# A change to a kernel

A Trainium2 kernel in Tile for eight cores. Each change is traced through the code before it is run; then its result is given, and at the end why.

## The inputs

From the reference program:

~~~python
kernel_name = 'mk_macaron_d1_jaxref_r4_a535d3'
~~~

The reference program's inputs, by name, type and shape, before any split over the cores:

~~~text
L0_attn_x: bfloat16 [1, 4096, 256]
L0_attn_WQ: bfloat16 [16, 16, 256]
L0_attn_WK: bfloat16 [16, 16, 256]
L0_attn_WV: bfloat16 [16, 16, 256]
L0_attn_WO: bfloat16 [16, 256, 16]
L0_ffn_W_exp: bfloat16 [256, 1024]
L0_ffn_b_exp: bfloat16 [1024]
L0_ffn_up_weights: bfloat16 [10, 512, 2, 2]
L0_ffn_up_bias: bfloat16 [1024]
L0_ffn_down_weights: bfloat16 [10, 512, 2, 2]
L0_ffn_W_con: bfloat16 [1024, 256]
L0_ffn_b_con: bfloat16 [256]
L0_ffn_down_bias: bfloat16 [256]
~~~

## The kernel

This version passes the check below.

~~~python
import numpy as np
import ml_dtypes
from concourse import mybir
import concourse.bass as bass
BF = mybir.dt.bfloat16
F32 = mybir.dt.float32
AF = mybir.ActivationFunctionType
ALU = mybir.AluOpType
SAFE = 57600.0
GROUP = [list(range(8))]
ALL8 = ("core_a", "core_b", "hbm")
EPS = 1e-5
def input_shard_spec():
    return {
        "L0_ffn_W_exp": (None, ALL8),
        "L0_ffn_b_exp": (ALL8,),
        "L0_ffn_up_bias": (ALL8,),
    }
def _bf(a):
    return np.ascontiguousarray(a).astype(ml_dtypes.bfloat16)
def _tables():
    p = np.arange(64)
    i = np.arange(128)
    rep = np.zeros((64, 14, 128), np.float32)
    for k in range(7):
        for ik in range(2):
            rep[:, 2 * k + ik, :] = ((p[:, None] >> k) == (i[None, :] >> (k + 1))) & (((i[None, :] >> k) & 1) == ik)
    msk = np.zeros((64, 128), np.float32)
    off = 0
    for k in range(7):
        s = 1 << k
        msk[:, off:off + s] = (p[:, None] & (s - 1)) == np.arange(s)[None, :]
        off += s
    fold = np.concatenate([rep.reshape(64, -1), msk], axis=1)
    ident = np.eye(128, dtype=np.float32)
    hmask = ((i[:, None] // 16) == np.arange(8)[None, :]).astype(np.float32)
    gen = np.concatenate([ident, hmask], axis=1)
    r = np.arange(128)
    causal = np.zeros((8, 128, 16), np.float32)
    sel = np.zeros((8, 128, 8), np.float32)
    for c in range(8):
        causal[c] = r[:, None] <= (16 * c + np.arange(16))[None, :]
        sel[c, :, c] = 1.0
    core = np.concatenate([causal, sel], axis=2)
    e16 = np.zeros((16, 8, 128), np.float32)
    for b in range(8):
        e16[b, b, :] = 1.0
        e16[8 + b, b, :] = 1.0
    past = np.zeros((8, 128, 8, 128), np.float32)
    p8, u16 = r // 16, r % 16
    for c in range(8):
        for t in range(8):
            past[c, :, t, :] = np.where((t < p8)[:, None] | ((t == p8)[:, None] & (r[None, :] <= (16 * c + u16)[:, None])), 0.0, -1e30)
    return _bf(fold), _bf(gen), _bf(core), _bf(e16.reshape(16, 1024)), _bf(past.reshape(8, 128, 1024))
def _zero_fill(eng, ap):
    eng.memset(ap, 0.0)
def kernel(tc, ins, outs):
    nc = tc.nc
    v, s, g, pe = nc.vector, nc.scalar, nc.gpsimd, nc.tensor
    ET = mybir.EngineType
    x = ins["L0_attn_x"]
    out = outs[0]
    t_fold, t_gen, t_core, t_e16, t_past = _tables()
    d_past = nc.inline_tensor(t_past, name="c_past")
    d_fold = nc.inline_tensor(t_fold, name="c_fold")
    d_gen = nc.inline_tensor(t_gen, name="c_gen")
    d_core = nc.inline_tensor(t_core, name="c_core")
    d_e16 = nc.inline_tensor(t_e16, name="c_esel")
    pid = nc.partition_id()
    with (
        tc.sbuf_pool(name="w", bufs=1) as wp,
        tc.sbuf_pool(name="a", bufs=2) as ap,
        tc.psum_pool(name="ps", bufs=2) as pp,
    ):
        def big():
            return pp.tile([128, 1536], F32, name="psS", tag="S", bufs=2)
        def misc(dt=F32, tag="m"):
            return pp.tile([128, 512 if dt == F32 else 1024], dt, name="psM", tag=tag, bufs=1)
        def bcast(dst, src, pat="R p f -> S p R f", **kw):
            return (dst, src, pat, kw)
        def gather(*items):
            with tc.collective(replica_groups=GROUP, shared_outs=[d[:] for d, _, _, _ in items], sems=len(items)) as cc:
                incs = [cc.remote_dma_broadcast_einops(d[:], sr, remote_sem=r, repeat=pat, **kw)
                        for r, (d, sr, pat, kw) in zip(cc.sems, items)]
                for r, inc, (d, _, _, _) in zip(cc.sems, incs, items):
                    cc.wait_inc(r, inc, acquire=[d[:]])
        wlo = wp.tile([64, 2, 7, 4], BF, name="wlo")
        for ud, nm in enumerate(("up", "down")):
            srcv = ins[f"L0_ffn_{nm}_weights"][0:7].rearrange("k (c p) a b -> c p k (a b)", c=8)
            nc.sync.dma_start(out=wlo[:, ud, :, :], in_=srcv[bass.ds(pid, 1)].rearrange("o p k e -> (o p) k e"))
        fold = wp.tile([64, 15 * 128], BF, name="fold", tag="r3")
        s.dma_start(out=fold[:], in_=d_fold[:, :])
        gen = wp.tile([128, 136], BF, name="gen")
        g.dma_start(out=gen[:], in_=d_gen[:, :])
        ident = gen[:, 0:128]
        hmask = gen[:, 128:136]
        wexp = wp.tile([128, 2, 128], BF, name="wexp")
        s.dma_start(out=wexp[:], in_=ins["L0_ffn_W_exp"][:, :].rearrange("(h p) i -> p h i", p=128))
        wexpT = wp.tile([128, 258], BF, name="wexpT")
        g.dma_start(out=wexpT[:, 256:257], in_=ins["L0_ffn_b_exp"][:].unsqueeze(1))
        whi = wp.tile([128, 2, 12, 4], BF, name="whi")
        for ud, nm in enumerate(("up", "down")):
            srcv = ins[f"L0_ffn_{nm}_weights"][7:10].rearrange("k (n p) a b -> p (k n) (a b)", p=128)
            g.dma_start(out=whi[:, ud, :, :], in_=srcv)
        core = wp.tile([128, 24], BF, name="core")
        nc.sync.dma_start(out=core[:], in_=d_core[bass.ds(pid, 1)].rearrange("o p f -> (o p) f"))
        causal = core[:, 0:16]
        sel = core[:, 16:24]
        xt = wp.tile([128, 4, 256], BF, name="xt")
        xv = x[0].rearrange("(i t c u) d -> i t c u d", i=4, t=8, c=8, u=16)
        for i in range(4):
            nc.sync.dma_start(out=xt[:, i, :], in_=xv[i, :, bass.ds(pid, 1), :, :])
        wcon = wp.tile([128, 8, 256], BF, name="wcon", tag="r0")
        g.dma_start(out=wcon[:], in_=ins["L0_ffn_W_con"][:, :].rearrange("(b p) n -> p b n", p=128))
        ub = wp.tile([128, 1], BF, name="ub")
        g.dma_start(out=ub[:], in_=ins["L0_ffn_up_bias"][:].unsqueeze(1))
        wqkv = wp.tile([128, 3, 2, 256], BF, name="wqkv", tag="r4")
        for j, nm in enumerate(("WQ", "WK", "WV")):
            nc.sync.dma_start(out=wqkv[:, j, :, :], in_=ins[f"L0_attn_{nm}"].rearrange("h k d -> (h k) d").rearrange("(m p) d -> p m d", p=128))
        brow = wp.tile([2, 256], BF, name="brow")
        nc.sync.dma_start(out=brow[0:1, :], in_=ins["L0_ffn_b_con"][:].unsqueeze(0))
        nc.sync.dma_start(out=brow[1:2, :], in_=ins["L0_ffn_down_bias"][:].unsqueeze(0))
        esel = wp.tile([16, 1024], BF, name="esel")
        nc.sync.dma_start(out=esel[:], in_=d_e16[:, :])
        won = wp.tile([128, 2, 16, 16], BF, name="won", tag="r6")
        for m in range(2):
            nc.sync.dma_start(out=won[:, m, :, :], in_=ins["L0_attn_WO"][:, 128 * m:128 * (m + 1), :].rearrange("h p v -> p h v"))
        wup = wp.tile([128, 8, 260], BF, name="wup")
        wdn = wp.tile([128, 8, 256], BF, name="wdn")
        bias16 = wp.tile([16, 128], BF, name="bias16")
        ones8 = wp.tile([8, 128], BF, name="ones8")
        ones2 = ones8[0:2, :]
        sq = [wp.tile([128, 4, 128], BF, name=f"sq{i}") for i in range(4)]
        nm = wp.tile([8, 4, 4], F32, name="nm")
        flag = wp.tile([128, 1], mybir.dt.int32, name="flag")
        expo = wp.tile([128, 4], F32, name="expo")
        hmf = wp.tile([128, 8], F32, name="hmf")
        wT = wp.tile([128, 3, 2, 256], BF, name="wT")
        woT = wp.tile([128, 2, 256], BF, name="woT")
        pdg = [wp.tile([128, 16, 128], BF, name=f"pdg{t}") for t in range(8)]
        x1 = [wp.tile([128, 256], F32, name=f"x1_{i}") for i in range(4)]
        x2 = [wp.tile([128, 256], F32, name=f"x2_{i}") for i in range(4)]
        qm = [wp.tile([128, 2, 8, 128], BF, name=f"qm{i}") for i in range(4)]
        kraw = [wp.tile([128, 8, 256], BF, name=f"kraw{i}") for i in range(4)]
        kall = [wp.tile([128, 2, 8, 128], BF, name=f"kall{i}") for i in range(4)]
        vall = [wp.tile([128, 8, 272], BF, name=f"vall{i}") for i in range(4)]
        xnT1 = [wp.tile([128, 2, 128], BF, name=f"xnT1_{i}") for i in range(4)]
        gT1 = [wp.tile([128, 8, 128], BF, name=f"gT1_{i}") for i in range(4)]
        vl = [wp.tile([128, 16, 17], BF, name=f"vl{i}") for i in range(2)]
        def stats(src, mv):
            st = ap.tile([128, 6], F32, name="st", tag="st")
            v.bn_stats(st[:], src)
            v.bn_aggr(mv, st[:])
        def rstd_of(var, n):
            rs = ap.tile([128, n], F32, name="rs", tag="rs")
            ve = ap.tile([128, n], F32, name="ve", tag="ve")
            v.tensor_scalar(ve[:], var, EPS, None, op0=ALU.add)
            g.tensor_tensor(rs[:], ve[:], expo[:, 0:n], op=ALU.pow)
            return rs
        def norm(src, mean, rs):
            xn = ap.tile([128, 256], BF, name="xn", tag="xn")
            v.tensor_scalar(xn[:], src, mean, rs, op0=ALU.subtract, op1=ALU.mult)
            return xn
        def transp(xn, p):
            for h in range(2):
                pe.transpose(p[:, 128 * h:128 * (h + 1)], xn[:, 128 * h:128 * (h + 1)], ident)
        def two(p):
            return p[:, 0:256].rearrange("p (a b) -> p a b", a=2)
        def up_bank(xnT, ph, q, b0, b1, bias=True):
            for b in range(b0, b1):
                for h in range(2):
                    pe.matmul(ph[:, 128 * b:128 * (b + 1)], lhsT=wup[:, 4 * q + b, 128 * h:128 * (h + 1)], rhs=xnT[:, h, :],
                              start=(b == 0 and h == 0), stop=(not bias and b == 3 and h == 1), skip_group_check=True)
            if b1 == 4 and bias:
                pe.matmul(ph[:, 0:512], lhsT=bias16[:], rhs=esel[:, 512 * q:512 * (q + 1)], start=False, stop=True, skip_group_check=True)
        def down(gT, py, b0=0, b1=8):
            if b0 == 0:
                pe.matmul(py, lhsT=ones2, rhs=brow[:], start=True, stop=False)
            for b in range(b0, b1):
                pe.matmul(py, lhsT=gT[:, b, :], rhs=wdn[:, b, :], start=False, stop=(b == 7))
        wsrc = wp.tile([128, 128], BF, name="wsrc")
        def warm(ps, n):
            for _ in range(n):
                pe.matmul(ps[:, 1024:1152], lhsT=wsrc[:], rhs=wsrc[:], start=True, stop=True, skip_group_check=True)
        with tc.manual_schedule(engines={ET.PE, ET.Activation, ET.DVE, ET.Pool}):
            v.memset(wsrc[:], 1.0)
            idle = big()
            warm(idle, 30)
            s.preload_act_table(AF.Gelu)
            v.memset(ones8[:], 1.0)
            v.memset(expo[:], -0.5)
            for k in range(2):
                v.memset(vl[k][:, :, 16:17], 1.0)
            yT = wp.tile([128, 258], BF, name="yT")
            v.memset(yT[:, 257:258], 0.0)
            wul = wp.tile([128, 260], BF, name="wul")
            v.memset(wul[:, 258:260], 0.0)
            v.tensor_copy(hmf[:], hmask)
            pt = misc(BF)
            for h in range(2):
                pe.transpose(pt[:, 128 * h:128 * (h + 1)], wexp[:, h, :], ident)
            s.copy(wexpT[:, 0:256], pt[:, 0:256])
            mlo = [wp.tile([128, 128], BF, name=f"mlo{u}") for u in range(2)]
            mch = [wp.tile([128, 128], F32, name=f"mch{u}") for u in range(2)]
            mbase = 15 * 128 - 128
            def lowmat(u, fps, between=None):
                off = 0
                offs = []
                for k in range(7):
                    S = 1 << k
                    xk = wp.tile([64, S, 4], BF, name=f"xk{u}{k}")
                    v.tensor_tensor(xk[:], fold[:, mbase + S - 1:mbase + 2 * S - 1].unsqueeze(2).broadcast_to([64, S, 4]),
                                    wlo[:, u, k, :].unsqueeze(1).broadcast_to([64, S, 4]), op=ALU.mult)
                    xf = xk[:].rearrange("p b (e i) -> p (b e) i", i=2)
                    for ik in range(2):
                        pe.matmul(fps[:, off:off + 2 * S], lhsT=fold[:, (2 * k + ik) * 128:(2 * k + ik + 1) * 128],
                                  rhs=xf[:, :, ik], start=(ik == 0), stop=(ik == 1))
                    if k < 5:
                        warm(idle, 1)
                    offs.append(off)
                    off += 2 * S
                if between:
                    between()
                cur, nxt = mch
                v.tensor_copy(cur[:, 0:2], fps[:, 0:2])
                for k in range(1, 7):
                    S = 1 << k
                    f = fps[:, offs[k]:offs[k] + 2 * S].rearrange("p (l e) -> p e l", e=2)
                    dst = (mlo[u] if k == 6 else nxt)[:, 0:2 * S].rearrange("p (e l) -> p e l", e=2)
                    v.tensor_tensor(dst, f, cur[:, 0:S].unsqueeze(1).broadcast_to([128, 2, S]), op=ALU.mult)
                    cur, nxt = nxt, cur
            lowmat(0, misc(tag="acc"))
            warm(idle, 24)
            h7 = whi[:, :, 0:4, :].rearrange("p u n (e i) -> p u n e i", e=2)
            h8 = whi[:, :, 4:8, :].rearrange("p u n (e i) -> p u n e i", e=2)
            h9 = whi[:, :, 8:12, :].rearrange("p u n (e i) -> p u n e i", e=2)
            chi = wp.tile([128, 2, 8, 8], F32, name="chi")
            c78 = wp.tile([128, 2, 8, 4], F32, name="c78")
            def chipath(u):
                for i9 in range(2):
                    for i8 in range(2):
                        c0 = 2 * i8 + 4 * i9
                        o = c78[:, u, c0:c0 + 2, :].rearrange("p i (b a) -> p i b a", b=2)
                        w7 = h7[:, u, i8 + 2 * i9, :, :].rearrange("p a i -> p i a").unsqueeze(2).broadcast_to([128, 2, 2, 2])
                        w8 = h8[:, u, 2 * i9:2 * i9 + 2, :, i8].rearrange("p a b -> p b a").unsqueeze(1).broadcast_to([128, 2, 2, 2])
                        g.tensor_tensor(o, w7, w8, op=ALU.mult)
                for i9 in range(2):
                    for j9 in range(2):
                        o = chi[:, u, 4 * i9:4 * i9 + 4, 4 * j9:4 * j9 + 4]
                        w9 = h9[:, u, :, j9, i9].unsqueeze(1).broadcast_to([128, 4, 4])
                        g.tensor_tensor(o, c78[:, u, 4 * i9:4 * i9 + 4, :], w9, op=ALU.mult)
            tmpc = wp.tile([128, 2, 8, 8], F32, name="tmpc")
            cown = wp.tile([128, 2, 8], F32, name="cown")
            selu = sel.unsqueeze(1).broadcast_to([128, 8, 8])
            def own(u):
                src = chi[:, u, :, :] if u == 0 else chi[:, u, :, :].rearrange("p a b -> p b a")
                v.tensor_tensor(tmpc[:, u, :, :], src, selu, op=ALU.mult)
                v.tensor_reduce(cown[:, u, :], tmpc[:, u, :, :], axis=mybir.AxisListType.X, op=ALU.add)
            chipath(0)
            for t in range(1, 5):
                _zero_fill(g, pdg[t][:, :, 0:16 * t])
            py = misc()
            pe.matmul(py[:, 0:257], lhsT=mlo[0][:], rhs=wexpT[:, 0:257], start=True, stop=True)
            warm(idle, 16)
            mv1 = wp.tile([128, 4, 2], F32, name="mv1")
            stats(xt[:, 0, :], mv1[:, 0, :])
            v.tensor_copy(yT[:, 0:257], py[:, 0:257])
            yall = wp.tile([128, 8, 258], BF, name="yall", tag="r1")
            gather(bcast(yall, yT[:]))
            own(0)
            diag = wp.tile([128, 8, 128], BF, name="diag", tag="r5")
            for c in range(8):
                s.activation(diag[:, c, :], ident, AF.Copy, scale=cown[:, 0, c:c + 1])
            chipath(1)
            _zero_fill(g, pdg[5][:, :, 0:80])
            lowmat(1, misc(tag="acc"), lambda: (stats(xt[:, 1, :], mv1[:, 1, :]), stats(xt[:, 2, :], mv1[:, 2, :])))
            warm(idle, 36)
            own(1)
            stats(xt[:, 3, :], mv1[:, 3, :])
            rs1 = rstd_of(mv1[:, :, 1], 4)
            pu = misc(tag="acc")
            pbi = misc()
            for c in range(8):
                pe.matmul(pbi[:, 0:1], lhsT=diag[:, c, :], rhs=yall[:, c, 256:257], start=(c == 0), stop=(c == 7))
            for h in range(2):
                for c in range(8):
                    pe.matmul(pu[:, 128 * h:128 * (h + 1)], lhsT=yall[:, c, 128 * h:128 * (h + 1)], rhs=diag[:, c, :], start=(c == 0), stop=(c == 7))
            bsum = wp.tile([128, 1], F32, name="bsum")
            v.tensor_tensor(bsum[:], pbi[:, 0:1], ub[:], op=ALU.add)
            v.tensor_copy(wul[:, 256:257], bsum[:])
            v.tensor_tensor(wul[:, 257:258], bsum[:], wul[:, 256:257], op=ALU.subtract)
            s.copy(wul[:, 0:256], pu[:, 0:256])
            gather(bcast(wup, wul[:]))
            pln = pp.tile([128, 3072], BF, name="psL", tag="S", bufs=2)
            def ln1_norm(i0):
                return [norm(xt[:, i, :], mv1[:, i, 0:1], rs1[:, i:i + 1]) for i in range(i0, i0 + 2)]
            def ln1_T(i0, xs):
                for i, xn in enumerate(xs):
                    for h in range(2):
                        o = 256 * (i0 + i) + 128 * h
                        pe.transpose(pln[:, o:o + 128], xn[:, 128 * h:128 * (h + 1)], ident)
            def ln1_copy(i0):
                for i in range(i0, i0 + 2):
                    v.tensor_copy(xnT1[i][:], pln[:, 256 * i:256 * (i + 1)].rearrange("p (a b) -> p a b", a=2))
            xs = ln1_norm(0)
            pd = misc(BF)
            pe.transpose(pd[:, 0:128], mlo[1][:], ident)
            mdT = wp.tile([128, 128], BF, name="mdT")
            v.tensor_copy(mdT[:], pd[:, 0:128])
            ln1_T(0, xs)
            warm(idle, 6)
            mdl = wp.tile([128, 8, 128], BF, name="mdl")
            for c in range(8):
                if c % 2:
                    s.activation(mdl[:, c, :], mdT[:], AF.Copy, scale=cown[:, 1, c:c + 1])
                else:
                    v.tensor_scalar(mdl[:, c, :], mdT[:], cown[:, 1, c:c + 1], None, op0=ALU.mult)
            pw = misc(tag="acc")
            for c in range(8):
                pe.matmul(pw[:, 0:256], lhsT=mdl[:, c, :], rhs=wcon[:, c, :], start=(c == 0), stop=(c == 7))
            wdl = wp.tile([128, 256], BF, name="wdl")
            s.copy(wdl[:], pw[:, 0:256])
            gather(bcast(wdn, wdl[:]))
            ln1_copy(0)
            xs = ln1_norm(2)
            ln1_T(2, xs)
            warm(idle, 8)
            bcol = wp.tile([128, 2, 8], BF, name="bcol")
            v.tensor_copy(bcol[:], wup[:, :, 256:258].rearrange("p b e -> p e b"))
            for t in range(6, 8):
                _zero_fill(g, pdg[t][:, :, 0:16 * t])
            def wtrans(j, tag):
                pq = misc(BF, tag=tag)
                for dh in range(2):
                    for m in range(2):
                        pe.transpose(pq[:, 256 * dh + 128 * m:256 * dh + 128 * (m + 1)], wqkv[:, j, m, 128 * dh:128 * (dh + 1)], ident)
                s.copy(wT[:, j, :, :], pq[:, 0:512].rearrange("p (a b) -> p a b", a=2))
            ln1_copy(2)
            bfull = wp.tile([128, 8], F32, name="bfull")
            v.tensor_tensor(bfull[:], wup[:, :, 256], wup[:, :, 257], op=ALU.add)
            def up_gelu(i):
                ph = big()
                for q in range(2):
                    up_bank(xnT1[i], ph[:, 512 * q:512 * (q + 1)], q, 0, 4)
                    yield
                s.activation(gT1[i][:], ph[:, 0:1024].rearrange("p (a b) -> p a b", a=8), AF.Gelu)
                yield
            pb = misc(BF)
            pe.transpose(pb[0:16, 0:128], bcol[:].rearrange("p e b -> p (e b)"), ident)
            v.tensor_copy(bias16[:], pb[0:16, 0:128])
            ug = [up_gelu(i) for i in range(4)]
            for _ in range(3):
                next(ug[0])
            wtrans(1, "acc")
            def qkv(i, tags=("m", "m")):
                py = misc(tag=tags[0])
                down(gT1[i], py[:, 0:256], 0, 3)
                yield
                down(gT1[i], py[:, 0:256], 3, 6)
                yield
                down(gT1[i], py[:, 0:256], 6, 8)
                v.scalar_tensor_tensor(x1[i][:], py[:, 0:256], 0.5, xt[:, i, :], op0=ALU.mult, op1=ALU.add)
                mv = ap.tile([128, 2], F32, name="mv", tag="mv")
                stats(x1[i][:], mv[:])
                rs = rstd_of(mv[:, 1:2], 1)
                xn = norm(x1[i][:], mv[:, 0:1], rs[:, 0:1])
                for _ in range(4 if i == 1 else 3):
                    yield
                p = misc(BF, tag=tags[1])
                transp(xn, p)
                xnT = ap.tile([128, 2, 128], BF, name="xnT2", tag="xnT2")
                v.tensor_copy(xnT[:], two(p))
                yield
                keep = []
                def squares():
                    g.tensor_tensor(sq[i][:, 0:2, :], keep[0][:], keep[0][:], op=ALU.mult)
                    g.tensor_tensor(sq[i][:, 2:4, :], kl[:].rearrange("p (a b) -> p a b", a=2), kl[:].rearrange("p (a b) -> p a b", a=2), op=ALU.mult)
                def qpart():
                    pq = misc(tag=tags[0])
                    for m in range(2):
                        for h in range(2):
                            pe.matmul(pq[:, 128 * m:128 * (m + 1)], lhsT=wT[:, 0, h, 128 * m:128 * (m + 1)], rhs=xnT[:, h, :], start=(h == 0), stop=(h == 1))
                    ql = ap.tile([128, 2, 128], BF, name="ql", tag="ql")
                    v.tensor_copy(ql[:], two(pq))
                    keep.append(ql)
                    for h in range(8):
                        (g if i == 0 and h > 5 else v).tensor_scalar(qm[i][:, :, h, :], ql[:], hmf[:, h:h + 1], None, op0=ALU.mult)
                if i > 0:
                    qpart()
                    yield
                kl = ap.tile([128, 256], BF, name="kl", tag="kl")
                pk = misc(tag=tags[0])
                for m in range(2):
                    for h in range(2):
                        pe.matmul(pk[:, 128 * m:128 * (m + 1)], lhsT=wT[:, 1, h, 128 * m:128 * (m + 1)], rhs=xnT[:, h, :], start=(h == 0), stop=(h == 1))
                v.tensor_copy(kl[:], pk[:, 0:256])
                yield
                pv = misc(tag=tags[1])
                for h in range(2):
                    pe.matmul(pv[:, 0:256], lhsT=xnT[:, h, :], rhs=wT[:, 2, h, :], start=(h == 0), stop=(h == 1))
                vli = vl[i % 2]
                (s.copy if i == 0 else v.tensor_copy)(vli[:, :, 0:16], pv[:, 0:256].rearrange("p (a b) -> p a b", a=16))
                gather(bcast(kraw[i], kl[:]),
                       bcast(vall[i], vli[:].rearrange("p a b -> p (a b)"), "R (t u) f -> S (R u) t f", sizes=dict(t=8, u=16)))
                if i > 0:
                    squares()
                yield
                if i == 0:
                    qpart()
                    squares()
            def place_k(i):
                for m in range(2):
                    v.tensor_copy(kall[i][:, m, :, :].rearrange("p t (r u) -> p t r u", r=8),
                                  kraw[i][:, :, 128 * m:128 * (m + 1)].rearrange("p r (t u) -> p t r u", t=8))
            def run(gen_, n=99):
                for _ in range(n):
                    if next(gen_, 0) == 0:
                        break
            q0 = qkv(0, ("m", "acc"))
            q1 = qkv(1)
            next(ug[1])
            run(q0, 3)
            run(ug[1])
            wtrans(2, "m")
            wtrans(0, "acc")
            run(ug[2])
            run(q0)
            run(ug[3])
            s.preload_act_table(AF.Exp)
            place_k(0)
            run(q1, 3)
        def norms(i):
            pn = misc()
            pe.matmul(pn[0:8, 0:512], lhsT=hmask, rhs=sq[i][:].rearrange("p a b -> p (a b)"), start=True, stop=True)
            v.tensor_reduce(nm[:, i, :], pn[0:8, 0:512].rearrange("p (j f) -> p j f", j=4), axis=mybir.AxisListType.X, op=ALU.max)
            yield
        def verdict():
            nmx = wp.tile([8, 4], F32, name="nmx")
            v.tensor_reduce(nmx[:], nm[:].rearrange("p i j -> p j i"), axis=mybir.AxisListType.X, op=ALU.max)
            nall = wp.tile([8, 8, 4], F32, name="nall")
            gather(bcast(nall, nmx[:]))
            nch = wp.tile([8, 4], F32, name="nch")
            v.tensor_reduce(nch[:], nall[:].rearrange("p r j -> p j r"), axis=mybir.AxisListType.X, op=ALU.max)
            prod = wp.tile([8, 2], F32, name="prod")
            v.tensor_tensor(prod[:], nch[:, 0:2], nch[:, 2:4], op=ALU.mult)
            ok = wp.tile([8, 2], BF, name="ok")
            v.tensor_scalar(ok[:], prod[:], SAFE, None, op0=ALU.is_le)
            for _ in range(6):
                yield
            pn = misc()
            pe.matmul(pn[:, 0:2], lhsT=ones8[:], rhs=ok[:], start=True, stop=True)
            cnt = wp.tile([128, 1], F32, name="cnt")
            v.tensor_reduce(cnt[:], pn[:, 0:2], axis=mybir.AxisListType.X, op=ALU.add)
            v.tensor_scalar(flag[:], cnt[:], 15.5, None, op0=ALU.is_lt)
            yield
        def wo_rows():
            pq = misc(BF)
            for hh in range(2):
                for m in range(2):
                    pe.transpose(pq[:, 256 * hh + 128 * m:256 * hh + 128 * (m + 1)], won[:, m, 8 * hh:8 * (hh + 1), :].rearrange("p a b -> p (a b)"), ident)
            v.tensor_copy(woT[:], pq[:, 0:512].rearrange("p (a b) -> p a b", a=2))
            yield
        def units_of(i):
            quads = [(T, qd) for T in range(8 * i) for qd in range(4)]
            full = [("f", i, quads[k:k + 3]) for k in range(0, len(quads), 3)]
            dg = []
            for tt in range(7, -1, -1):
                if 128 - 16 * tt > 64:
                    dg += [("d", i, tt, 0), ("d", i, tt, 1)]
                else:
                    dg += [("d", i, tt, 2)]
            return full + dg
        units = [u for i in range(4) for u in units_of(i)]
        last_of = {}
        first_of = {}
        for a, u in enumerate(units):
            last_of[u[1]] = a
            first_of.setdefault(u[1], a)
        def score(u):
            ps = big()
            i = u[1]
            if u[0] == "f":
                for b, (T, qd) in enumerate(u[2]):
                    m, j = qd // 2, qd % 2
                    pe.matmul(ps[:, 512 * b:512 * (b + 1)], lhsT=kall[T // 8][:, m, T % 8, :], rhs=qm[i][:, m, 4 * j:4 * j + 4, :], start=True, stop=True)
            else:
                tt, mm = u[2], u[3]
                lo = 16 * tt
                n = 128 - lo
                for j in range(2):
                    if mm < 2:
                        pe.matmul(ps[:, 512 * j:512 * j + 4 * n], lhsT=kall[i][:, mm, tt, :], rhs=qm[i][:, mm, 4 * j:4 * j + 4, lo:128], start=True, stop=True)
                    else:
                        pe.matmul(ps[:, 512 * j:512 * j + 8 * n], lhsT=kall[i][:, j, tt, :], rhs=qm[i][:, j, :, lo:128], start=True, stop=True)
            return ps
        def expo_of(u, ps):
            i = u[1]
            if u[0] == "f":
                nb = len(u[2])
                pt = ap.tile([128, 12, 128], BF, name="pt", tag="pt", bufs=3)
                s.activation(pt[:, 0:4 * nb, :], ps[:, 0:512 * nb].rearrange("p (a b) -> p a b", b=128), AF.Exp, scale=0.25)
                return [(T, 4 * qd + a, pt[:, 4 * b + a, :]) for b, (T, qd) in enumerate(u[2]) for a in range(4)]
            tt, mm = u[2], u[3]
            lo = 16 * tt
            n = 128 - lo
            pd = pdg[tt]
            h0, nh = (8 * mm, 8) if mm < 2 else (0, 16)
            src = ps[:, 0:1024].rearrange("p (j f) -> p j f", j=2)[:, :, 0:nh // 2 * n].rearrange("p j (a b) -> p j a b", b=n)
            s.activation(pd[:, h0:h0 + nh, lo:128].rearrange("p (j a) b -> p j a b", j=2), src, AF.Exp, scale=0.25)
            v.tensor_tensor(pd[:, h0:h0 + nh, lo:lo + 16], pd[:, h0:h0 + nh, lo:lo + 16], causal.unsqueeze(1).broadcast_to([128, nh, 16]), op=ALU.mult)
            return [(8 * i + tt, h, pd[:, h, :]) for h in range(h0, h0 + nh)]
        accs = {}
        def weigh(a, items):
            i = units[a][1]
            st = a == first_of[i]
            if st:
                accs[i] = misc(tag="acc")
            for k, (T, h, p) in enumerate(items):
                pe.matmul(accs[i][:, 17 * h:17 * h + 17], lhsT=p, rhs=vall[T // 8][:, T % 8, 17 * h:17 * h + 17],
                          start=(st and k == 0), stop=(a == last_of[i] and k == len(items) - 1), skip_group_check=True)
        def normalize(i):
            accv = accs[i][:, 0:272].rearrange("p (a b) -> p a b", a=16)
            rec = ap.tile([128, 16], F32, name="rec", tag="rec")
            v.reciprocal(rec[:], accv[:, :, 16])
            at = ap.tile([128, 16, 16], BF, name="at", tag="at")
            v.tensor_tensor(at[:], accv[:, :, 0:16], rec[:].unsqueeze(2).broadcast_to([128, 16, 16]), op=ALU.mult)
            return at
        hpre = [wp.tile([128, 1024], F32, name=f"hpre{i}", tag=f"r{i}") for i in range(3)]
        xnT3 = [wp.tile([128, 2, 128], BF, name=f"xnT3_{i}") for i in range(4)]
        def post(i, at):
            p = misc(BF)
            transp(at[:].rearrange("p a b -> p (a b)"), p)
            aT = ap.tile([128, 2, 128], BF, name="aT", tag="aT")
            v.tensor_copy(aT[:], two(p))
            yield
            po = misc()
            for h in range(2):
                pe.matmul(po[:, 0:256], lhsT=aT[:, h, :], rhs=woT[:, h, :], start=(h == 0), stop=(h == 1))
            v.tensor_tensor(x2[i][:], po[:, 0:256], x1[i][:], op=ALU.add)
            yield from second_half(i, i < 3)
        def second_half(i, spread):
            mv = ap.tile([128, 2], F32, name="mv", tag="mv")
            stats(x2[i][:], mv[:])
            rs = rstd_of(mv[:, 1:2], 1)
            xn = norm(x2[i][:], mv[:, 0:1], rs[:, 0:1])
            yield
            yield
            p = misc(BF)
            transp(xn, p)
            v.tensor_copy(xnT3[i][:], two(p))
            yield
            if spread:
                for q in range(2):
                    ph = misc()
                    for b in range(4):
                        up_bank(xnT3[i], ph[:, :], q, b, b + 1, False)
                        if b < 3:
                            yield
                    v.tensor_tensor(hpre[i][:, 512 * q:512 * (q + 1)].rearrange("p (b f) -> p b f", b=4), ph[:, :].rearrange("p (b f) -> p b f", b=4),
                                    bfull[:, 4 * q:4 * q + 4].unsqueeze(2).broadcast_to([128, 4, 128]), op=ALU.add)
                    yield
        og = [wp.tile([128, 8, 256], BF, name=f"og{i}") for i in range(4)]
        def attend_max(i, past):
            nb = 2 * (i + 1)
            at = ap.tile([128, 16, 16], BF, name="ats", tag="ats", bufs=1)
            for m in range(2):
                with tc.For_i(0, 8) as h:
                    def scores(kb):
                        c, t0 = kb // 2, 4 * (kb % 2)
                        ps = misc()
                        pe.matmul(ps[:, 0:512], lhsT=qm[i][:].rearrange("p m h q -> p (m h q)")[:, bass.ds(h * 128 + 1024 * m, 128)],
                                  rhs=kall[c][:, m, t0:t0 + 4, :], start=True, stop=True)
                        if c < i:
                            return ps[:, 0:512]
                        sm = wp.tile([128, 512], F32, name="sm", tag="r4")
                        v.tensor_tensor(sm[:], ps[:, 0:512], past[:, 128 * t0:128 * t0 + 512], op=ALU.add)
                        return sm[:]
                    mx = ap.tile([128, 8], F32, name="mx", tag="mx", bufs=1)
                    for kb in range(nb):
                        v.tensor_reduce(mx[:, kb:kb + 1], scores(kb), axis=mybir.AxisListType.X, op=ALU.max)
                    nmax = ap.tile([128, 2], F32, name="nmax", tag="nmax", bufs=1)
                    v.tensor_reduce(nmax[:, 0:1], mx[:, 0:nb], axis=mybir.AxisListType.X, op=ALU.max)
                    v.tensor_scalar(nmax[:, 1:2], nmax[:, 0:1], -0.25, None, op0=ALU.mult)
                    o = ap.tile([128, 17], F32, name="o", tag="o", bufs=1)
                    v.memset(o[:], 0.0)
                    for kb in range(nb):
                        c, t0 = kb // 2, 4 * (kb % 2)
                        pb_ = wp.tile([128, 512], BF, name="pb", tag="r5")
                        s.activation(pb_[:], scores(kb), AF.Exp, scale=0.25, bias=nmax[:, 1:2])
                        pT = misc(BF)
                        for t in range(4):
                            pe.transpose(pT[:, 128 * t:128 * (t + 1)], pb_[:, 128 * t:128 * (t + 1)], ident)
                        pk_ = ap.tile([128, 512], BF, name="pk", tag="pk", bufs=1)
                        v.tensor_copy(pk_[:], pT[:, 0:512])
                        po = misc()
                        for t in range(4):
                            pe.matmul(po[:, 0:17], lhsT=pk_[:, 128 * t:128 * (t + 1)],
                                      rhs=vall[c][:, t0 + t, bass.ds(h * 17 + 136 * m, 17)], start=(t == 0), stop=(t == 3))
                        v.tensor_tensor(o[:], po[:, 0:17], o[:], op=ALU.add)
                    rc = ap.tile([128, 1], F32, name="rc", tag="rc", bufs=1)
                    v.reciprocal(rc[:], o[:, 16:17])
                    v.tensor_scalar(at[:].rearrange("p a b -> p (a b)")[:, bass.ds(h * 16 + 128 * m, 16)], o[:, 0:16], rc[:, 0:1], None, op0=ALU.mult)
            p = misc(BF)
            transp(at[:].rearrange("p a b -> p (a b)"), p)
            aT = ap.tile([128, 2, 128], BF, name="aTs", tag="aTs", bufs=1)
            v.tensor_copy(aT[:], two(p))
            po = misc()
            for h in range(2):
                pe.matmul(po[:, 0:256], lhsT=aT[:, h, :], rhs=woT[:, h, :], start=(h == 0), stop=(h == 1))
            return po[:, 0:256]
        def with_max():
            past = wp.tile([128, 1024], BF, name="past", tag="r3")
            g.dma_start(out=past[:], in_=d_past[bass.ds(pid, 1)].rearrange("o p f -> (o p) f"))
            sends = []
            for i in range(4):
                v.tensor_tensor(x2[i][:], attend_max(i, past), x1[i][:], op=ALU.add)
                for _ in second_half(i, False):
                    pass
                for q in range(2):
                    ph = misc()
                    up_bank(xnT3[i], ph[:, :], q, 0, 4)
                    s.activation(gT1[i][:, 4 * q:4 * q + 4, :], ph[:, :].rearrange("p (a b) -> p a b", a=4), AF.Gelu)
                sends.append(emit(i, gT1[i]))
            gather(*sends)
            for i in range(4):
                store(g, i)
        def store(eng, i):
            eng.dma_start(out=out[0, 1024 * i:1024 * (i + 1), :].rearrange("(t q) d -> q t d", t=8), in_=og[i][:])
        def emit(i, gt, tag="m"):
            py = misc(tag=tag)
            down(gt, py[:, 0:256])
            xo = ap.tile([128, 256], BF, name="xo", tag="xo", bufs=4)
            v.scalar_tensor_tensor(xo[:], py[:, 0:256], 0.5, x2[i][:], op0=ALU.mult, op1=ALU.add)
            return bcast(og[i], xo[:], "R (t u) f -> S (R u) t f", sizes=dict(t=8, u=16))
        with tc.manual_schedule(engines={ET.PE, ET.Activation}):
            fill = [q1, qkv(2), qkv(3), wo_rows()] + [norms(i) for i in range(4)] + [verdict()]
            sc = {}
            placed = {0}
            def ensure(u):
                if u[1] not in placed:
                    placed.add(u[1])
                    place_k(u[1])
            for a in range(2):
                ensure(units[a])
                sc[a] = score(units[a])
            prev = None
            for a, u in enumerate(units):
                items = expo_of(u, sc.pop(a))
                if a + 2 < len(units):
                    ensure(units[a + 2])
                    sc[a + 2] = score(units[a + 2])
                if prev is not None:
                    weigh(a - 1, prev)
                    if a - 1 == last_of[units[a - 1][1]]:
                        i = units[a - 1][1]
                        fill.append(post(i, normalize(i)))
                prev = items
                while fill and next(fill[0], 0) == 0:
                    fill.pop(0)
            assert not fill
            weigh(len(units) - 1, prev)
            idle = big()
            warm(idle, 6)
            p3 = post(3, normalize(3))
            for i in range(3):
                s.activation(gT1[i][:], hpre[i][:].rearrange("p (a b) -> p a b", a=8), AF.Gelu)
            next(p3)
            warm(idle, 6)
            next(p3)
            sends = [emit(0, gT1[0], "acc"), emit(1, gT1[1], "acc")]
            for _ in range(2):
                next(p3)
            ph = big()
            for q in range(2):
                up_bank(xnT3[3], ph[:, 512 * q:512 * (q + 1)], q, 0, 4)
            s.activation(gT1[3][:], ph[:, 0:1024].rearrange("p (a b) -> p a b", a=8), AF.Gelu)
            sends.append(emit(2, gT1[2], "acc"))
            sends.append(emit(3, gT1[3]))
            gather(*sends)
        for i in range(4):
            store(nc.sync, i)
        big_scores = nc.values_load(flag[0:1, 0:1], min_val=0, max_val=1)
        with tc.If(big_scores > 0):
            with_max()
~~~

## The check

Each version is built for the chip and then run in the instruction-level simulator with its race detector on. The run must end, and the outputs must be finite and agree with the reference within bounds. A version can fail by a data race, a semaphore race, a deadlock, NaN or inf, wrong values, a read of memory that it has not written, or a refusal by the build. The simulator fills memory that was never written with NaN and refuses most reads of bytes that still belong to an earlier tile. Tile gives a tile its slot at its first write; tiles of one tag take their slots in the order in which the code first writes them, while other ready work may be reordered; a deadlock over slots is found when the kernel is built.

## Change 1, to the kernel above

~~~diff
--- before.py
+++ after.py
@@ -463,12 +463,14 @@
         def units_of(i):
             quads = [(T, qd) for T in range(8 * i) for qd in range(4)]
             full = [("f", i, quads[k:k + 3]) for k in range(0, len(quads), 3)]
-            dg = []
+            banks = []
             for tt in range(7, -1, -1):
-                if 128 - 16 * tt > 64:
-                    dg += [("d", i, tt, 0), ("d", i, tt, 1)]
-                else:
-                    dg += [("d", i, tt, 2)]
+                nh = 16 if tt > 5 else 8 if tt > 3 else 4
+                banks += [(tt, h0, nh) for h0 in range(0, 16, nh)]
+            dg, k = [], 0
+            for n in (3, 3, 3, 3, 3, 3, 2, 2):
+                dg.append(("d", i, banks[k:k + n]))
+                k += n
             return full + dg
         units = [u for i in range(4) for u in units_of(i)]
         last_of = {}
@@ -484,14 +486,14 @@
                     m, j = qd // 2, qd % 2
                     pe.matmul(ps[:, 512 * b:512 * (b + 1)], lhsT=kall[T // 8][:, m, T % 8, :], rhs=qm[i][:, m, 4 * j:4 * j + 4, :], start=True, stop=True)
             else:
-                tt, mm = u[2], u[3]
-                lo = 16 * tt
-                n = 128 - lo
-                for j in range(2):
-                    if mm < 2:
-                        pe.matmul(ps[:, 512 * j:512 * j + 4 * n], lhsT=kall[i][:, mm, tt, :], rhs=qm[i][:, mm, 4 * j:4 * j + 4, lo:128], start=True, stop=True)
-                    else:
-                        pe.matmul(ps[:, 512 * j:512 * j + 8 * n], lhsT=kall[i][:, j, tt, :], rhs=qm[i][:, j, :, lo:128], start=True, stop=True)
+                for b, (tt, h0, nh) in enumerate(u[2]):
+                    lo = 16 * tt
+                    n = 128 - lo
+                    for k in range(0, nh, min(nh, 8)):
+                        m, h = (h0 + k) // 8, (h0 + k) % 8
+                        w = min(nh, 8)
+                        pe.matmul(ps[:, 512 * b + k * n:512 * b + (k + w) * n], lhsT=kall[i][:, m, tt, :], rhs=qm[i][:, m, h:h + w, lo:128],
+                                  start=True, stop=True, skip_group_check=True)
             return ps
         def expo_of(u, ps):
             i = u[1]
@@ -500,15 +502,24 @@
                 pt = ap.tile([128, 12, 128], BF, name="pt", tag="pt", bufs=3)
                 s.activation(pt[:, 0:4 * nb, :], ps[:, 0:512 * nb].rearrange("p (a b) -> p a b", b=128), AF.Exp, scale=0.25)
                 return [(T, 4 * qd + a, pt[:, 4 * b + a, :]) for b, (T, qd) in enumerate(u[2]) for a in range(4)]
-            tt, mm = u[2], u[3]
-            lo = 16 * tt
-            n = 128 - lo
-            pd = pdg[tt]
-            h0, nh = (8 * mm, 8) if mm < 2 else (0, 16)
-            src = ps[:, 0:1024].rearrange("p (j f) -> p j f", j=2)[:, :, 0:nh // 2 * n].rearrange("p j (a b) -> p j a b", b=n)
-            s.activation(pd[:, h0:h0 + nh, lo:128].rearrange("p (j a) b -> p j a b", j=2), src, AF.Exp, scale=0.25)
-            v.tensor_tensor(pd[:, h0:h0 + nh, lo:lo + 16], pd[:, h0:h0 + nh, lo:lo + 16], causal.unsqueeze(1).broadcast_to([128, nh, 16]), op=ALU.mult)
-            return [(8 * i + tt, h, pd[:, h, :]) for h in range(h0, h0 + nh)]
+            items = []
+            b = 0
+            while b < len(u[2]):
+                tt, h0, nh = u[2][b]
+                c = 1
+                while b + c < len(u[2]) and u[2][b + c][0] == tt:
+                    c += 1
+                lo = 16 * tt
+                n = 128 - lo
+                h1 = h0 + c * nh
+                src = ps[:, 512 * b:512 * (b + c)].rearrange("p (c f) -> p c f", c=c)[:, :, 0:nh * n].rearrange("p c (a q) -> p c a q", q=n)
+                s.activation(pdg[tt][:, h0:h1, lo:128].rearrange("p (c a) q -> p c a q", c=c), src, AF.Exp, scale=0.25)
+                with tc.high_priority():
+                    v.tensor_tensor(pdg[tt][:, h0:h1, lo:lo + 16], pdg[tt][:, h0:h1, lo:lo + 16],
+                                    causal.unsqueeze(1).broadcast_to([128, h1 - h0, 16]), op=ALU.mult)
+                items += [(8 * i + tt, h, pdg[tt][:, h, :]) for h in range(h0, h1)]
+                b += c
+            return items
         accs = {}
         def weigh(a, items):
             i = units[a][1]
@@ -518,6 +529,9 @@
             for k, (T, h, p) in enumerate(items):
                 pe.matmul(accs[i][:, 17 * h:17 * h + 17], lhsT=p, rhs=vall[T // 8][:, T % 8, 17 * h:17 * h + 17],
                           start=(st and k == 0), stop=(a == last_of[i] and k == len(items) - 1), skip_group_check=True)
+        def keep_warm(i, n):
+            for _ in range(n):
+                pe.matmul(accs[i][:, 384:512], lhsT=wsrc[:], rhs=wsrc[:], start=False, stop=False, skip_group_check=True)
         def normalize(i):
             accv = accs[i][:, 0:272].rearrange("p (a b) -> p a b", a=16)
             rec = ap.tile([128, 16], F32, name="rec", tag="rec")
@@ -637,7 +651,7 @@
             sc = {}
             placed = {0}
             def ensure(u):
-                if u[1] not in placed:
+                if u[0] == "d" and u[1] not in placed:
                     placed.add(u[1])
                     place_k(u[1])
             for a in range(2):
@@ -654,20 +668,26 @@
                     if a - 1 == last_of[units[a - 1][1]]:
                         i = units[a - 1][1]
                         fill.append(post(i, normalize(i)))
+                    if u[1] == 0 or (u[1] == 3 and u[0] == "d"):
+                        keep_warm(u[1], 4)
                 prev = items
-                while fill and next(fill[0], 0) == 0:
-                    fill.pop(0)
+                for _ in range(2 if u[1] == 0 else 1):
+                    while fill and next(fill[0], 0) == 0:
+                        fill.pop(0)
             assert not fill
             weigh(len(units) - 1, prev)
             idle = big()
-            warm(idle, 6)
+            warm(idle, 10)
             p3 = post(3, normalize(3))
             for i in range(3):
                 s.activation(gT1[i][:], hpre[i][:].rearrange("p (a b) -> p a b", a=8), AF.Gelu)
             next(p3)
             warm(idle, 6)
             next(p3)
-            sends = [emit(0, gT1[0], "acc"), emit(1, gT1[1], "acc")]
+            warm(idle, 4)
+            sends = [emit(0, gT1[0], "acc")]
+            warm(idle, 8)
+            sends.append(emit(1, gT1[1], "acc"))
             for _ in range(2):
                 next(p3)
             ph = big()
~~~

### Trace

1. The diff, in order.
 - `units_of`: diagonal units become lists of up to three `(tt, h0, nh)` bank entries.
 - `score`, `expo_of`: one PSUM bank of the `S` tile per entry. Exp and the causal multiply run once per run of equal `tt`; the multiply sits under `tc.high_priority()`.
 - `keep_warm`: dummy matmuls into `accs[i][:, 384:512]` (tag `acc`).
 - `ensure`: `place_k` waits for the first "d" unit.
 - Loop: `keep_warm` calls, and two fill steps per unit while `u[1] == 0`.
 - Tail: more `warm(idle, …)` between and before the emits.

2. Do the chunk sizes cover the list? `tt`=7,6 give one bank each (nh=16), 5,4 two each (nh=8), 3..0 four each (nh=4): 1+1+2+2+16 = 22. The tuple sums to 3·6+2·2 = 22. Units: [7, 6, 5a], [5b, 4a, 4b], [3a, 3b, 3c], [3d, 2a, 2b], [2c, 2d, 1a], [1b, 1c, 1d], [0a, 0b], [0c, 0d]. Every head of every `tt` appears once.

3. Does each bank hold its scores? nh·n is 16·16=256, 16·32=512, 8·48=384, 8·64=512, then 4·80, 4·96, 4·112 and 4·128=512. None exceeds 512 fp32, and three banks are the 1536 columns of `big()`. With nh=16, k runs 0 and 8: for `tt`=6 the outputs are columns 0:256 and 256:512, with m=0 then 1 and h=0. With `h0`=12, m=1, h=4, w=4. Head 8m+h matches the full units' `4 * qd + a` numbering.

4. Two `start=True` matmuls share a bank when nh=16. The second clears the first one's written bits; the Trainium skill's PSUM page says bits are cleared, not data, and nothing accumulates there afterwards. The scores survive.

5. Exp shapes: unit 2 has b=0, c=3, nh=4, n=80. `src` is three banks at step 512, columns 0:320, viewed [128,3,4,80]; the output is `pdg[3][:, 0:12, 48:128]` viewed the same. In unit 0, c=1 three times, for `tt`=7, 6 and 5 (heads 0:8). In unit 4, c=2 covers 2c, 2d (heads 8:16), then 1a. Only columns the matmuls wrote are read. Three free dimensions were already used by the removed activation, and ScalarE may read PSUM.

6. Are the left parts of `pdg` still zero? `_zero_fill` writes `0:16*t` for t=1..5 and 6..7 in the first block, and exp writes only `lo:128`. The multiply touches `lo:lo+16` of the same heads just exponentiated, so each head is masked once before its `items` are read by `weigh`. For unit 3, exp of 3d precedes `weigh(2)` in code, on other heads: at worst an extra wait, backward in code. No cycle.

7. Could `high_priority` break an order? It introduces no new tile, and its operands depend on the exp by Tile's tracking. The builder's treatment of the context manager is not printed; a priority only chooses among ready work.

8. Does `keep_warm` hurt the accumulator? Its first call is at a=1, after `weigh(0, …)`, whose first matmul has `start=True` and clears the whole bank on four quadrants. Columns 384:512 then have clear bits, so the first dummy overwrites and later ones add 128 each: finite. Columns 0:272 are disjoint, and being `start=False` it clears nobody's bits. Does `accs[u[1]]` exist? For i=0, a=1..7 follow unit 0. For i=3 "d", a starts at 89, after the full units created `accs[3]`. The last unit is weighed after the loop, so no dummy falls after the closing `stop`. Can it collide with DVE? `normalize(i)` is the only reader and comes after all dummies of that i.

9. Does `place_k` still precede its readers? Unit counts are now 8, 11+8, 22+8, 32+8 = 97. Full units of i read `kall[T // 8]` with T<8i, chunks whose "d" units were all earlier. Chunk 1's first "d" is unit 19, ensured at a=17; chunk 2's is unit 49, chunk 3's unit 89. Chunk 0 is in `placed`. All four get placed, which `with_max` also needs.

10. Is `qm[i]` written in code before its first score? `run(q1, 3)` leaves q1 at yield 3; steps 1–3 use its remaining waits, step 4 transposes, step 5 runs `qpart`, step 7 gathers. Unit 8 is scored at a=6, after 12 steps (old: unit 12 at a=10, after 10). `qkv(2)` takes steps 8–16 with `qm[2]` at 14; unit 27 is scored at a=25, after 33. `qkv(3)` takes 17–25; unit 57 comes far later. `kraw[1]` gathers at step 7 (a=3), before a=17. All hold.

11. Does `assert not fill` hold? Base work: 25, then `wo_rows` 26, norms 27–30, verdict 31–37. Steps after iteration a≥8 are 16+(a−7). `post` yields 12 times. post(0) takes 38–49 and post(1) 50–61; post(2), appended at a=57, finishes its yields at a=68 and pops at 69. Loop end is a=96: empty. `at` has two slots: `normalize(0)` at a=8, `normalize(1)` at a=27, post(0) reads the first at a=29, and `normalize(2)` comes at a=57. There is no slot cycle.

12. `pt` bufs=3: the tile of a−3 is read by `weigh(a-3)`, issued at a−2, before exp of a. `S` bufs=2: `score(a+2)` follows `expo_of(a)`, which frees a slot. PSUM stays at 3·2+1+1 = 8 banks.

13. Tail: `idle` holds one `S` slot, and its last warm precedes `ph = big()`, which takes the other. `emit(1)`'s `acc` tile follows the DVE read of `emit(0)`, tracked by Tile; the warms write only `idle`'s third bank, columns 1024:1152.

14. No fault follows. The riskiest new access is `keep_warm` inside a live accumulation bank, closed by `start=False` on columns outside 0:272 after the group's single `start=True`. Delayed `place_k` is closed by the "d" ordering of units. Forecast: the version should pass, with a small residue for the unprinted `high_priority`.

Verdict before the run: it passes the check (chance of passing: 90 in 100).

### Result

The version passed the check.

## Why change 1 passed

A near version read memory that it had not written, or went out of bounds:

~~~text
concourse.bass_interp.WorkerFailure: Worker process crashed during simulation: 1 (exit code 1), 2 (exit code 1), 3 (exit code 1), 4 (exit code 1), 5 (exit code 1), 6 (exit code 1), 7 (exit code 1), 8 (exit code 1)
Worker 1 raised RuntimeError: Attempt to read data for sbuf tensor kraw1_182 (id: 55) accessed memory that's uninitialized
(The other workers' errors are in this exception's `raised`, and on stderr.)
~~~

From that version to this one:

~~~diff
--- before.py
+++ after.py
@@ -652,5 +652,5 @@
             placed = {0}
             def ensure(u):
-                if u[1] not in placed:
+                if u[0] == "d" and u[1] not in placed:
                     placed.add(u[1])
                     place_k(u[1])
@@ -672,6 +672,7 @@
                         keep_warm(u[1], 4)
                 prev = items
-                while fill and next(fill[0], 0) == 0:
-                    fill.pop(0)
+                for _ in range(2 if u[1] == 0 else 1):
+                    while fill and next(fill[0], 0) == 0:
+                        fill.pop(0)
             assert not fill
             weigh(len(units) - 1, prev)
~~~

All eight cores push into `kraw[1]`, and `cc.wait_inc(r, inc, acquire=[d[:]])` makes this core's accesses to that buffer wait for the data only when they are traced after it, so `place_k(1)` must come after the gather that fills `kraw[1]`. The traced order can be read from the code; the message shows the breach.

That gather is the seventh fill step left to `q1` after `run(q1, 3)`. Steps 1 to 3 use up yields, step 4 transposes, step 5 runs `qpart`, step 6 makes `kl`, and step 7 gathers.

The repacking cuts chunk 0 from 12 units to 8, so unit 8 is the first of chunk 1 and `ensure(units[a + 2])` meets it at a=6. The near version called `place_k` for any unit kind and ran one fill step per unit. Only six steps preceded that call, so it copied a `kraw[1]` that nothing had written. The message names `kraw1_182` as uninitialized.

This version differs in two places. The test `u[0] == "d"` moves the call to unit 19, met at a=17. The line `for _ in range(2 if u[1] == 0 else 1):` brings the gather to a=3. By the count, either line alone puts the gather first (not run). Full units of chunk 1 read only `kall[0]`, so the later placement takes nothing from them. With 12 units and one step each, the kernel before the change reached `place_k(1)` at a=10, after ten steps.

The trace in hindsight. The forecast was right. Steps 9 and 10 decided it: they put the gather of `kraw[1]` at step 7 (a=3) and its placement at a=17, and checked `qm[1]` before unit 8. A recount agrees: 97 units, and 12 fill steps before a=6. Step 7 rested on the unprinted `tc.high_priority()`; the result settles that the build takes it and that the run stays correct in the simulator. The pass also agrees with step 8 on `keep_warm` in the live accumulation bank and with step 4 on two starts in one bank, though it settles nothing about the chip.

To carry over. When a change shortens a loop that also drives side work one step per trip, recount at which trip each consumer is traced and whether the side work's writing step comes earlier in the code.
